# A change to a kernel

A Trainium2 kernel in raw Bass. Each change is traced through the code before it is run; then its result is given, and at the end why.

## The inputs

From the reference program:

~~~python
kernel_name = 'mk_xattn_ffn_d2_seqx_r4_27e445'
~~~

The reference program's inputs, by name, type and shape:

~~~text
x: float32 [4, 512, 256]
ctx_1024: float32 [4, 1601, 256]
mask_Bx1xSxS2_ik1: int32 [4, 1, 512, 1601]
L0_xattn_Wq: float32 [256, 256]
L0_xattn_bq: float32 [256]
L0_xattn_Wk: float32 [256, 256]
L0_xattn_bk: float32 [256]
L0_xattn_Wv: float32 [256, 256]
L0_xattn_bv: float32 [256]
L0_ffn_w_q: float32 [256, 512]
L0_ffn_w_k: float32 [256, 512]
L0_ffn_w_gate: float32 [256, 64]
L0_ffn_value_experts: float32 [8, 8, 256, 64]
L0_ffn_output_experts: float32 [8, 8, 64, 256]
L1_xattn_wq_w: float32 [256, 256]
L1_xattn_wq_b: float32 [256]
L1_xattn_wk_w: float32 [256, 256]
L1_xattn_wk_b: float32 [256]
L1_xattn_wv_w: float32 [256, 256]
L1_xattn_wv_b: float32 [256]
L1_xattn_fo_w: float32 [256, 256]
L1_xattn_fo_b: float32 [256]
L1_ffn_gate_weight: float32 [32, 256]
L1_ffn_gate_up_proj: float32 [32, 384, 256]
L1_ffn_down_proj: float32 [32, 256, 192]
~~~

## The kernel

This version passes the check below. Parts that the changes do not touch are left out, as marked.

~~~python
from contextlib import ExitStack, contextmanager
import numpy as np
import concourse.bass as bass
from concourse import mybir
ALU = mybir.AluOpType
ACT = mybir.ActivationFunctionType
AX_X = mybir.AxisListType.X
F32 = mybir.dt.float32
BF16 = mybir.dt.bfloat16
I32 = mybir.dt.int32
P = 128
NB, S, D = 4, 512, 256
SK = 1601
NT = S // P
# ... lines 15 to 35 left out
ED, KD = 32, 8
# ... lines 37 to 54 left out
class Build:
# ... lines 56 to 58 left out
    def sb(self, ctx, name, shape, dt=F32):
        return ctx.enter_context(self.nc.sbuf_tensor(name, shape, dt))
# ... lines 61 to 110 left out
def norm_part_gpsimd(g, n, part, r):
    m = n.memory
    t = (slice(0, NT - 1), slice(NT - 1, NT))[part]
    g.wait_ge(n.aggr, NT * r + (NT - 1, NT)[part])
    g.tensor_scalar(m.var[:, t], m.mv[:, t, 1], EPS, None, ALU.add).then_inc(n.var, 1)
    g.wait_ge(n.var, 2 * r + part + 1)
    g.tensor_tensor(m.rstd[:, t], m.var[:, t], m.minus_half[:, t], ALU.pow).then_inc(n.rstd, 1)
def norm_tensor(pe, k, n, xn, bank=0):
    for t in range(NT):
        pe.wait_ge(n.normed, t + 1)
        for c in range(NC):
            mm = pe.transpose(k.ps[:, bank + c, t * P:(t + 1) * P], xn[:, t, c * P:(c + 1) * P], k.ident[:, :])
    mm.then_inc(n.turned, 1)
def turned_scalar(act, k, n, xT, bank=0):
    act.wait_ge(n.turned, 1)
    k.nc.scalar.copy(xT[:, 0, :], k.ps[:, bank, :]).then_inc(n.xT_a, 1)
def turned_vector(v, k, n, xT, bank=0):
    v.wait_ge(n.turned, 1)
    v.tensor_copy(xT[:, 1, :], k.ps[:, bank + 1, :]).then_inc(n.xT_v, 1)
def turned_wait(eng, n):
    eng.wait_ge(n.xT_a, 1)
    eng.wait_ge(n.xT_v, 1)
def setup(k, A):
    nc = k.nc
    ones_done, sel_done, loaded, eps_done = (k.sem(x) for x in ("set_zero", "set_sel", "set_weights", "set_eps"))
    numbered = k.sem("set_numbers")
    with nc.Block(no_gpsimd_drain=True) as block:
        @block.gpsimd
        def _(g):
            number = k.xr[:, :, TOKEN:ROW].bitcast(I32)
            for half in range(2):
                g.iota(number[half * P // 2:(half + 1) * P // 2], pattern=[[1, NT], [0, 1]], base=SPARE,
                       channel_multiplier=NT).then_inc(numbered, 1)
                g.wait_ge(numbered, half + 1)
            g.iota(k.token[:, :], pattern=[[P, NT]], base=0, channel_multiplier=1).then_inc(numbered, 1)
            g.wait_ge(numbered, 3)
            g.memset(k.ident[:, :], 0.0).then_inc(ones_done, 1)
            g.memset(k.identb[:, :], 0.0).then_inc(ones_done, 1)
            g.memset(k.causal[:, :], 0.0).then_inc(ones_done, 1)
            g.memset(k.sel[:, :, :], 0.0).then_inc(ones_done, 1)
            g.memset(k.onesb[:, :], 1.0).then_inc(ones_done, 1)
            g.memset(k.before[:, :], 0.0).then_inc(ones_done, 1)
            g.wait_ge(ones_done, 6)
            g.affine_select(out=k.before[:, :], in_=k.before[:, :], compare_op=ALU.is_ge, fill=1.0, base=0,
                            pattern=[[-1, P]], channel_multiplier=1).then_inc(sel_done, 1)
            for m in (k.ident, k.identb):
                g.affine_select(out=m[:, :], in_=m[:, :], compare_op=ALU.not_equal, fill=1.0, base=0,
                                pattern=[[-1, P]], channel_multiplier=1).then_inc(sel_done, 1)
            g.affine_select(out=k.causal[:, :], in_=k.causal[:, :], compare_op=ALU.is_ge, fill=MASKED, base=0,
                            pattern=[[-1, P]], channel_multiplier=1).then_inc(sel_done, 1)
            for part in range(3):
                g.wait_ge(sel_done, 4 + part)
                v = k.sel[:, :, :].rearrange("p e (a i) -> p e a i", a=2)
                g.affine_select(out=v, in_=v, compare_op=ALU.not_equal, fill=1.0, base=-EB * part,
                                pattern=[[-1, EB], [-3 * EB, 2], [0, DB]], channel_multiplier=1).then_inc(sel_done, 1)
            g.wait_ge(sel_done, 7)
        @block.vector
        def _(v):
            v.memset(k.xr[:, :, 0:TOKEN], 0.0).then_inc(eps_done, 1)
            for m in k.norm_memory.values():
                v.memset(m.minus_half[:, :], -0.5).then_inc(eps_done, 1)
            for e in range(EB):
                v.memset(k.desc[:, e:e + 1], float(EB - e)).then_inc(eps_done, 1)
            v.memset(k.gp[:, :, :], 0.0).then_inc(eps_done, 1)
            for e in range(ED):
                v.memset(k.base[:, e:e + 1], float(NSLOT - CAP * e)).then_inc(eps_done, 1)
            v.memset(k.carry[:, :], 0.0).then_inc(eps_done, 1)
        @block.sync
        def _(sp):
            weights = list(k.weights(A))
            for i, (dst, src) in enumerate(weights[:FIRST_WEIGHTS]):
                sp.dma_start(dst, src).then_inc(loaded, 16)
                if i == 0:
                    for c in range(NC):
                        sp.dma_start(k.ctxTA[:, c], A["ctxT"][0, c * P:(c + 1) * P]).then_inc(k.ld_ctxT, 16)
            sp.dma_start(k.xx[0][:, :, :], A["x"][0].rearrange("(t p) d -> p t d", p=P)).then_inc(k.ld_x, 16)
            k.late_weights = weights[FIRST_WEIGHTS:]
            sp.wait_ge(loaded, 16 * FIRST_WEIGHTS)
def scatter_row(g, k, i, t, done):
    j = t * KD + i
# ... lines 191 to 199 stand in the diff
        self.n = NormSems(k, "nd", f"{name}_nd")
        (self.l_mm, self.l_top, self.l_sub, self.exped, self.top8, self.out8, self.picked, self.den, self.rden,
         self.weight, self.counted, self.pos_done, self.carried, self.shifted, self.placed, self.keyed, self.sorted,
         self.slotted, self.token, self.moved, self.kept) = (
            k.sem(f"{name}_{x}") for x in (
                "l_mm", "l_top", "l_sub", "exped", "top8", "out8", "picked", "den", "rden", "weight", "counted",
                "pos", "carried", "shifted", "placed", "keyed", "sorted", "slotted", "token", "moved", "kept"))
        self.x = k.xr[:, :, 0:D]
        self.xT = k.sb(own, f"{name}_xT", [P, NC, S]) if xT is None else xT
        self.lmax = k.sb(own, f"{name}_lmax", [P, NT])
        self.dn = k.sb(own, f"{name}_dn", [P, 2, NT])
        self.best = k.sb(own, f"{name}_best", [P, NT, KD])
        self.selb = k.sb(own, f"{name}_selb", [P, NT, ED], BF16)
        self.nearest = k.sb(own, f"{name}_nearest", [P, NT, KD])
        self.logit, self.e, self.rest, self.pos, self.far, self.place, self.key = (
            k.sb(own, f"{name}_{x}", [P, NT, ED]) for x in ("logit", "e", "rest", "pos", "far", "place", "key"))
    def keep(self, sp, b):
        sp.dma_start(self.k.total[S * b:S * (b + 1)].rearrange("(t p) d -> p t d", p=P), self.x).then_inc(self.kept, 16)
    def logits(self, pe, bank):
        k = self.k
        for t in range(NT):
            for c in range(NC):
                mm = pe.matmul(k.ps[:, bank, t * ED:(t + 1) * ED], self.xT[:, c, t * P:(t + 1) * P], k.wgD[:, c, :],
                               start=c == 0, stop=c == NC - 1)
        mm.then_inc(self.l_mm, 1)
    def shift(self, v, bank, r=0):
        ps = self.k.ps[:, bank, 0:NT * ED].rearrange("p (t e) -> p t e", e=ED)
        v.wait_ge(self.l_mm, r + 1)
        v.tensor_reduce(self.lmax[:, :], ps, AX_X, ALU.max).then_inc(self.l_top, 1)
        v.wait_ge(self.l_top, r + 1)
        v.tensor_tensor(self.logit[:, :, :], ps, self.lmax[:, :].unsqueeze(2).to_broadcast([P, NT, ED]),
                        ALU.subtract).then_inc(self.l_sub, 1)
    def exponentials(self, act, r=0):
        act.wait_ge(self.l_sub, r + 1)
        self.k.nc.scalar.activation(self.e[:, :, :], self.logit[:, :, :], ACT.Exp).then_inc(self.exped, 1)
    def choose(self, v, r=0):
        k = self.k
        v.wait_ge(self.exped, r + 1)
        for t in range(NT):
            v.max(self.best[:, t, :], self.e[:, t, :]).then_inc(self.top8, 1)
        for t in range(NT):
            v.wait_ge(self.top8, NT * r + t + 1)
            v.match_replace(self.rest[:, t, :], self.best[:, t, :], self.e[:, t, :], -1.0).then_inc(self.out8, 1)
        v.wait_ge(self.out8, NT * (r + 1))
        v.tensor_scalar(self.selb[:, :, :], self.rest[:, :, :], 0.0, None, ALU.is_lt).then_inc(self.picked, 1)
        v.tensor_reduce(self.dn[:, 0, :], self.best[:, :, :], AX_X, ALU.add).then_inc(self.den, 1)
        v.wait_ge(self.den, r + 1)
        v.reciprocal(self.dn[:, 1, :], self.dn[:, 0, :]).then_inc(self.rden, 1)
        v.wait_ge(self.rden, r + 1)
        v.tensor_tensor(k.xr[:, :, WEIGHT:TOKEN], self.e[:, :, :], self.dn[:, 1, :].unsqueeze(2).to_broadcast([P, NT, ED]),
                        ALU.mult).then_inc(self.weight, 1)
    def counts(self, pe, bank, r=0):
        k = self.k
        at = lambda t: k.ps[:, bank, (NT + t) * ED:(NT + t + 1) * ED]
        pe.wait_ge(self.picked, r + 1)
        for t in range(NT + 1):
            for i in range(min(t, NT)):
                mm = pe.matmul(at(t), k.onesb[:, :], self.selb[:, i, :], start=i == 0, stop=t == NT and i == NT - 1)
            if t < NT:
                mm = pe.matmul(at(t), k.before[:, :], self.selb[:, t, :], start=t == 0, stop=True)
        mm.then_inc(self.counted, 1)
    def places(self, v, bank, r=0):
        k = self.k
        wide = [P, NT, ED]
        v.wait_ge(self.counted, r + 1)
        ps = k.ps[:, bank, NT * ED:2 * NT * ED].rearrange("p (t e) -> p t e", e=ED)
        v.tensor_tensor(self.pos[:, :, :], ps, k.carry[:, :].unsqueeze(1).to_broadcast(wide), ALU.add).then_inc(self.pos_done, 1)
        v.wait_ge(self.pos_done, r + 1)
        v.tensor_tensor(k.carry[:, :], k.carry[:, :], k.ps[:, bank, 2 * NT * ED:(2 * NT + 1) * ED], ALU.add).then_inc(self.carried, 1)
        v.tensor_tensor(self.far[:, :, :], k.base[:, :].unsqueeze(1).to_broadcast(wide), self.pos[:, :, :],
                        ALU.subtract).then_inc(self.shifted, 1)
        v.wait_ge(self.shifted, r + 1)
        v.scalar_tensor_tensor(self.place[:, :, :], self.pos[:, :, :], float(CAP), self.far[:, :, :], ALU.is_lt,
                               ALU.mult).then_inc(self.placed, 1)
        v.wait_ge(self.placed, r + 1)
        v.scalar_tensor_tensor(self.key[:, :, :], self.rest[:, :, :], 0.0, self.place[:, :, :], ALU.is_lt,
                               ALU.mult).then_inc(self.keyed, 1)
        v.wait_ge(self.keyed, r + 1)
        for t in range(NT):
            v.max(self.nearest[:, t, :], self.key[:, t, :]).then_inc(self.sorted, 1)
# ... lines 280 to 1403 left out
    banks, before, masks, jobs, count, whole = [], [], [], {}, {"act": 0, "dve": 0}, set()
# ... lines 1405 to 1459 left out
def attention_c(k, A):
# ... lines 1461 to 1483 left out
        _, _, _, reader, before, all_of_it = JOBS[name]
        eng.wait_ge((freed_a, freed_v)[reader == "v"], before + (reads or all_of_it))
    with ExitStack() as own:
# ... lines 1487 to 1615 left out
        def _(g):
# ... lines 1617 to 1657 left out
            def scatters(b, first, n):
                for j in range(first, first + n):
                    scatter_row(g, k, j // NT, j % NT, k.scattered)
            def beside(b, a, i):
                if i == 5:
                    values_of(NG * b + a + 1)
                if b >= 1:
# ... lines 1665 to 1671 left out
                    if (a, i) == (2, 2):
                        g.wait_ge(r.slotted, b)
                        g.wait_ge(k.scattered, 16 * (ZFILL + NB + 2) + 16 * NT * KD * (b - 1))
# ... lines 1675 to 1925 left out
        def _(v):
# ... lines 1927 to 1965 left out
            def finish(b, half):
                filled_by(v, ("f", b, half))
                v.wait_ge(xb_done, b + 1)
                if half == 0:
                    v.wait_ge(k.scattered, 16 * (ZFILL + NB + 2) + 16 * NT * KD * b)
# ... lines 1971 to 2002 left out
                        head(b + 1)
                    if g == 1 and u == 17 and b >= 1:
                        r.shift(v, bank_of(("logits", b - 1)), b - 1)
                    if g == 1 and u == 20 and b >= 1:
                        r.choose(v, b - 1)
                    if g == 1 and u == 26 and b >= 1:
                        r.places(v, bank_of(("counts", b - 1)), b - 1)
                if G + 1 < NGB:
                    split_maxima(G + 1)
                    maxima_rows(G + 1)
            for u in range(GH * NKT * (NGB - 1), GH * NKT * NGB):
                i, h = divmod(u - GH * NKT * (NGB - 1), GH)
                if MASKS[u][0] == "dve":
                    bank_free(v, FREE[u])
                    v.tensor_copy(ps[0:KW[i], BANKS[u], :], maskT[0:KW[i], i, :]).then_inc(mask_v, 1)
                if (i, h) == (3, 3):
                    outputs(NGB - 2)
            outputs(NGB - 1)
            v.wait_ge(xb_done, NB)
            v.wait_ge(r.n.normed, NT * (NB - 1))
            for t in range(NT + 1):
                if t < NT:
                    v.wait_ge(f_last, t // 2 + 1)
                    v.tensor_tensor(k.xl[:, t, :], ps[:, LAST + t // 2, t % 2 * D:(t % 2 + 1) * D], xb[:, (NB - 1) % 2, t, :], ALU.add).then_inc(x_last, 1)
                if t >= 1:
                    v.wait_ge(x_last, t)
                    v.bn_stats(r.n.memory.stats[:, t - 1, :], k.xl[:, t - 1, :]).then_inc(r.n.stats, 1)
            for t in range(NT):
                v.wait_ge(r.n.stats, NT * (NB - 1) + t + 1)
                v.bn_aggr(r.n.memory.mv[:, t, :], r.n.memory.stats[:, t, :]).then_inc(r.n.aggr, 1)
def experts(k, A, out):
    nc, ps = k.nc, k.ps
    ld_w = [k.sem(f"e_ld_w{i}") for i in range(NW)]
    ld = [k.sem(f"e_ld{i}") for i in range(NE)]
    ld_sum = [k.sem(f"e_ld_sum{b}") for b in range(NB)]
    (r_turned, r_ev, turned, bT_ev, g_mm, u_mm, silu, h_done, d_mm, o_ev, copied, summed, warm) = (
        k.sem("e_" + x) for x in ("r_turned", "r_ev", "turned", "bT_ev", "g_mm", "u_mm", "silu", "h", "d_mm", "o_ev",
                                  "copied", "summed", "warm"))
    F2 = FD - P
    ROUTED = 16 * (ZFILL + NB + 2) + 16 * NT * KD * (NB - 1)
    HALF = [e % 2 for e in range(ED)]
    BEFORE = [e // 2 for e in range(ED)]
    COMING = [min(ED, PRE + e) for e in range(ED + 1)]
    LOGIT, XT = 5, 6
    TURN, GATE, UP, OUT = 0, 2, 4, ((6, 7), (1, 5))
    with ExitStack() as own:
        r = Route(k, own, "r")
        turns = r.xT[:, :, :].rearrange("p c s -> p (c s)").rearrange("p (a c s) -> p a c s", a=2, c=NC)
        at, n = 2 * NC * FD, 2 * NC * FD + 2 * D
        w = k.sb(own, "e_w", [P, NW - KEPT - 4, n])
        ring = k.we + [m[:, i * n:(i + 1) * n] for m in (k.masks, k.keys0) for i in range(2)]
        ring += [w[:, i] for i in range(NW - KEPT - 4)]
        def weights(e):
            return ring[e % NW]
        def up(e):
            return weights(e)[:, 0:at].rearrange("p (c n) -> p c n", c=NC)
        def down(e, j):
            return weights(e)[:, at + j * D:at + (j + 1) * D]
        buf = k.sb(own, "e_buf", [P, NE, 2, ROW])
        cuts = [0, 2 * NC * CAP, 4 * NC * CAP, 4 * NC * CAP + 2 * CAP, 4 * NC * CAP + 2 * CAP + 2 * P]
        bT, sg, hT, hT2 = (k.raw[:, i:j] for i, j in zip(cuts, cuts[1:]))
        bT = bT.rearrange("p (a c s) -> p a c s", a=2, c=NC)
        sg = sg.rearrange("p (a i s) -> p a i s", a=2, i=2)
        hT = hT.rearrange("p (a s) -> p a s", a=2)
        hT2 = hT2.rearrange("p (a s) -> p a s", a=2)
        o = k.sb(own, "e_o", [P, NO, 2, D])
        sums = k.sb(own, "e_sums", [P, 2, NB, NT, D])
        scrap = k.sb(own, "e_scrap", [P, 1])
        block = own.enter_context(nc.Block())
        def landed(eng, e):
            eng.wait_ge(k.added[HALF[e]], 32 * (BEFORE[e] + 1))
        @block.gpsimd
        def _(g):
            m = r.n.memory
            g.tensor_scalar(m.var[:, :], m.mv[:, :, 1], EPS, None, ALU.add).then_inc(r.n.var, 1)
            g.wait_ge(r.n.var, 1)
            g.tensor_tensor(m.rstd[:, :], m.var[:, :], m.minus_half[:, :], ALU.pow).then_inc(r.n.rstd, 1)
            g.wait_ge(k.scattered, ROUTED)
            r.tokens(g)
            g.wait_ge(r.slotted, 1)
# ... lines 2083 to 2089 stand in the diff
                if BEFORE[e]:
                    g.wait_ge(k.added[HALF[e]], 32 * BEFORE[e])
                for s in range(2):
                    g.indirect_dma_start(out=(k.total, k.odd)[HALF[e]][:, :], out_offset=bass.IndirectOffsetOnAxis(
                        ap=buf[:, e % NE, s, TOKEN:ROW].bitcast(I32), axis=0), in_=o[:, e % NO, s, :], in_offset=None,
                        bounds_check=SPARE + CAP - 1, oob_is_err=True, compute_op=ALU.add).then_inc(k.added[HALF[e]], 16)
        @block.sync
        def _(sp):
            def load_weights(e):
                if e >= NW:
                    sp.wait_ge(d_mm, e - NW + 1)
                sp.dma_start(weights(e), A["D_w"][e]).then_inc(ld_w[e % NW], 16)
            sp.dma_start(k.total[S * (NB - 1):S * NB].rearrange("(t p) d -> p t d", p=P), k.xl[:, :, :]).then_inc(r.kept, 16)
            for e in range(KEPT, COMING[0]):
                load_weights(e)
            sp.wait_ge(k.scattered, ROUTED)
            for e in range(ED):
                if e < KD:
                    sp.wait_ge(k.last[e], 16 * NT)
                if e >= NE:
                    landed(sp, e - NE)
                sp.dma_start(buf[:, e % NE], k.table[e * CAP:(e + 1) * CAP].rearrange("(p s) d -> p s d", p=P)).then_inc(ld[e % NE], 16)
                for i in range(COMING[e], COMING[e + 1]):
                    load_weights(i)
            for half, total in enumerate((k.total, k.odd)):
                sp.wait_ge(k.added[half], 32 * HALF.count(half))
                for b in range(NB):
                    sp.dma_start(sums[:, half, b], total[S * b:S * (b + 1), :].rearrange(
                        "(p t) d -> p t d", p=P)).then_inc(ld_sum[b], 16)
            for b in range(NB):
                sp.wait_ge(summed, b + 1)
                sp.dma_start(out[b].rearrange("(p t) d -> p t d", p=P), sums[:, 0, b]).then_inc(copied, 16)
            sp.wait_ge(copied, 16 * NB)
        @block.tensor
        def _(pe):
            for half in range(2):
                for t in range(2 * half, 2 * half + 2):
                    pe.wait_ge(r.n.normed, t + 1)
                    for c in range(NC):
                        mm = pe.transpose(ps[:, XT + half, c * 2 * P + t % 2 * P:c * 2 * P + (t % 2 + 1) * P],
                                          r.x[:, t, c * P:(c + 1) * P], k.ident[:, :])
                mm.then_inc(r_turned, 1)
            for t in range(NT):
                if t % 2 == 0:
                    pe.wait_ge((r.n.xT_a, r.n.xT_v)[t // 2], 1)
                for c in range(NC):
                    mm = pe.matmul(ps[:, LOGIT, t * ED:(t + 1) * ED], turns[:, t // 2, c, t % 2 * P:(t % 2 + 1) * P],
                                   k.wgD[:, c, :], start=c == 0, stop=c == NC - 1)
            mm.then_inc(r.l_mm, 1)
            r.counts(pe, LOGIT)
            def turn(e):
                pe.wait_ge(ld[e % NE], 16 * (e // NE + 1))
                if e >= 1:
                    pe.wait_ge(bT_ev, e)
                for c in range(NC):
                    for s in range(2):
                        mm = pe.transpose(ps[:, TURN, c * CAP + s * P:c * CAP + (s + 1) * P],
                                          buf[:, e % NE, s, c * P:(c + 1) * P], k.ident[:, :])
                mm.then_inc(turned, 1)
            def out_of(e):
                pe.wait_ge(h_done, 3 * (e + 1))
                if e >= 2:
                    pe.wait_ge(o_ev, 2 * (e - 1))
                for s in range(2):
                    pe.matmul(ps[:, OUT[e % 2][s], 0:D], hT[:, e % 2, s * P:(s + 1) * P], down(e, 0), start=True, stop=False)
                for s in range(2):
                    mm = pe.matmul(ps[:, OUT[e % 2][s], 0:D], hT2[s * F2:(s + 1) * F2, e % 2, :],
                                   down(e, 1)[s * F2:(s + 1) * F2, :], start=False, stop=True)
                mm.then_inc(d_mm, 1)
            turn(0)
            pe.wait_ge(k.loaded_late, 16 * (3 + KEPT))
            for e in range(ED):
                if e >= KEPT:
                    pe.wait_ge(ld_w[e % NW], 16 * (e // NW + (e % NW >= KEPT)))
                pe.wait_ge(bT_ev, e + 1)
                if e >= 2:
                    pe.wait_ge(h_done, 3 * (e - 1))
                for bank, half, cols, done in ((GATE + e % 2, 0, 0, None), (GATE + e % 2, 1, 2 * P, g_mm), (UP, 0, P, u_mm)):
                    if done is u_mm and e >= 1:
                        pe.wait_ge(h_done, 3 * (e - 1) + 1)
# ... lines 2170 to 2172 left out
                    if done:
                        mm.then_inc(done, 1)
# ... lines 2175 to 2227 left out
class Row(Build):
    def __init__(self, nc, ctx):
# ... lines 2230 to 2251 left out
        self.before = sb("before", [P, P], BF16)
# ... lines 2253 to 2255 left out
        self.slot = sb("slot", [P, NT * KD], I32)
# ... lines 2257 to 2273 left out
        self.last = [ctx.enter_context(nc.semaphore(f"last{i}")) for i in range(KD)]
# ... lines 2275 to 2377 left out
~~~

## The check

Each version is built for the chip and then run in the instruction-level simulator with its race detector on. The run must end, and the outputs must be finite and agree with the reference within bounds. A version can fail by a data race, a semaphore race, a deadlock, NaN or inf, wrong values, a read of memory that it has not written, or a refusal by the build. The simulator fills memory that was never written with NaN and refuses most reads of bytes that still belong to an earlier tile.

## Change 1, to the kernel above

~~~diff
--- before.py
+++ after.py
@@ -191,9 +191,6 @@
     g.indirect_dma_start(out=k.table[:, :], out_offset=bass.IndirectOffsetOnAxis(
         ap=k.slot[:, j:j + 1], axis=0), in_=k.xr[:, t, :], in_offset=None,
         bounds_check=NSLOT - 1, oob_is_err=False).then_inc(done, 16)
-def scatter_rows(g, k, choice, done):
-    for t in range(NT):
-        scatter_row(g, k, choice, t, done)
 class Route:
     def __init__(self, k, own, name, xT=None):
         self.k = k
@@ -2083,7 +2080,11 @@
             g.wait_ge(r.weight, 1)
             g.wait_ge(r.n.normed, NT)
             for i in range(KD):
-                scatter_rows(g, k, i, k.last[i])
+                scatter_row(g, k, i, 0, k.last[i])
+                if i >= 1:
+                    g.wait_ge(k.last[i - 1], 16 * NT)
+                for t in range(1, NT):
+                    scatter_row(g, k, i, t, k.last[i])
             g.wait_ge(r.kept, 16)
             for e in range(ED):
                 g.wait_ge(o_ev, 2 * (e + 1))
~~~

### Trace

1. The diff, hunk by hunk.
   - Hunk 1 deletes the module function `scatter_rows`. It touches no buffer.
   - Hunk 2, in the gpsimd block of `experts`, replaces the call per choice `i` by `scatter_row(g, k, i, 0, k.last[i])`, a new `g.wait_ge(k.last[i - 1], 16 * NT)` for i >= 1, and a loop over t = 1..3. It touches `k.slot`, `k.xr`, `k.table` and semaphores `k.last[0..7]`.

2. Are the same scatters still issued? NT = 512 // 128 = 4 and KD = 8. `scatter_row` uses `j = t * KD + i`.
   - i = 0: j = 0, then 8, 16, 24.
   - i = 3: j = 3, then 11, 19, 27.
   - i = 7: j = 7, then 15, 23, 31.
   
   That is 32 scatters covering columns 0..31 of `k.slot`, shape `[P, NT * KD]`. The old loop issued the same 32 in the same order. Each has the same source `k.xr[:, t, :]`, bounds and increment. Nothing is lost or doubled.

3. Does the new wait reach its value? `k.last[i]` gets 16 from t = 0 and 48 from t = 1..3, total 64 = `16 * NT`.
   - i = 0: no wait, so index -1 is never used. Four scatters raise `last[0]` to 64.
   - i = 1: t = 0 is issued, then the wait needs `last[0]` >= 64. All four of its DMAs were issued earlier on gpsimd.
   - i = 4: the wait is on `last[3]`, whose last three scatters were issued in the trip before.
   - i = 7: the wait is on `last[6]`, complete in the same way.
   
   The wait is never on the current `last[i]`, whose remaining 48 would come after it. Each wait therefore depends only on work already issued.

4. Can a cycle pass through another engine? The scatters need `r.slotted`, `r.weight` and `r.n.normed`, all waited before the loop in unchanged lines. Sync runs `sp.wait_ge(k.last[e], 16 * NT)` for e < 8 and reads the table; a scatter in flight needs nothing from sync. For e = 0 sync waits for `last[0]`, as before. For e = 7 it waits for `last[7]`, whose scatters follow the gpsimd wait on `last[6]`. No edge runs back from sync, PE or DVE into the new waits.

5. Could different increments meet the wait? Four DMAs share `last[i]`. The Trainium skill's DMA page warns that a partial count on a shared semaphore does not say which DMA landed. Here 64 is the full total of all four, so no partial subset meets it. The printed creation is one semaphore for each i, with no clear shown. Gpsimd and sync both wait on the same full value, and reading by two waiters consumes nothing.

6. Does the sync read still follow every scatter into its rows? `base` is `NSLOT - CAP * e`, so a lower expert has the larger key. `v.max` sorts descending, so choice i is the i-th lowest expert index of a token among those whose position is below `CAP`. Expert e can occur only at choices 0..e. Sync has waited `last[0]`..`last[e]` before reading `k.table[e * CAP:(e + 1) * CAP]`. For e = 2, choices 0, 1 and 2 are complete. For e >= 8 all eight are complete. The new order of instructions does not alter this: t = 0 of choice i+1 may fly beside choice i, which was allowed before too.

7. Are the sources stable during a longer scatter phase? `k.xr` is written by the norm, `r.weight` and the token numbering; in the last round those are complete or were waited before the loop. Printed PE and DVE lines of `experts` only read `r.x`. Slower gpsimd progress delays the accumulating DMAs, which still wait `r.kept` and `2 * (e + 1)` on `o_ev`. `o_ev` needs table loads that sync makes after `last`; those scatters precede on gpsimd, so no circle forms.

8. Is the deleted name still used? The only printed call was in this loop; `attention_c` defines `scatters`, which calls `scatter_row` directly. Whether omitted lines call it cannot be seen, and no printed line does.

9. Operand legality: `scatter_row` is unchanged and t stays within 0..3; the wait is an ordinary one on gpsimd. No storage grows.

10. Weighing: the riskiest change is the gpsimd wait on `last[i - 1]`, placed between two scatters. It is closed by all four increments of the previous choice having been issued in the preceding trip. The edit only adds order. The remaining doubt is an unseen caller of `scatter_rows`. The forecast is that the version passes.

Verdict before the run: it passes the check (chance of passing: 95 in 100).

### Result

The version passed the check. It also gave the right result on a Trainium2 chip.

## Why change 1 passed

A near version failed with a semaphore race:

~~~text
SemaphoreRace: Pool (I-18355) waits for semaphore $103 last0 >= 48, which can be met by Pool (I-18343) (incremented it to 16), Pool (I-18346) (incremented it to 32), Pool (I-18349) (incremented it to 48) and also by Pool (I-18346) (incremented it to 32), Pool (I-18349) (incremented it to 48), Pool (I-18352) (incremented it to 64): on hardware the wait may pass after either.
~~~

From that version to this one:

~~~diff
--- before.py
+++ after.py
@@ -192,7 +192,4 @@
         ap=k.slot[:, j:j + 1], axis=0), in_=k.xr[:, t, :], in_offset=None,
         bounds_check=NSLOT - 1, oob_is_err=False).then_inc(done, 16)
-def scatter_rows(g, k, choice, done):
-    for t in range(NT):
-        scatter_row(g, k, choice, t, done)
 class Route:
     def __init__(self, k, own, name, xT=None):
@@ -2084,7 +2081,9 @@
             g.wait_ge(r.n.normed, NT)
             for i in range(KD):
-                scatter_rows(g, k, i, k.last[i])
-                if i + 1 < KD:
-                    g.wait_ge(k.last[i], 16 * (NT - 1))
+                scatter_row(g, k, i, 0, k.last[i])
+                if i >= 1:
+                    g.wait_ge(k.last[i - 1], 16 * NT)
+                for t in range(1, NT):
+                    scatter_row(g, k, i, t, k.last[i])
             g.wait_ge(r.kept, 16)
             for e in range(ED):
~~~

The risk is a wait on a semaphore that several outstanding DMAs share. `scatter_row` adds 16 on completion, and four scatters (t = 0..3) share `k.last[i]`, so its total is 64.

The near version issued all four and then ran `g.wait_ge(k.last[i], 16 * (NT - 1))`, which is 48. Its message says that `last0 >= 48` can be met by I-18343, I-18346 and I-18349, and also by I-18346, I-18349 and I-18352. Any three of the four may complete first, so the wait does not say which scatter has landed.

This version waits with `g.wait_ge(k.last[i - 1], 16 * NT)`. The value 64 is the whole total, so only all four together meet it. The next choice's t = 0 scatter, issued ahead of that wait, increments `k.last[i]`, a different semaphore, and cannot fill the count. The wait cannot hang either, because every increment of `k.last[i - 1]` was issued in the previous trip.

The rule is in the message and matches the skill page on DMA: DMAs in flight on one semaphore, with no order between their increments, leave an intermediate value ambiguous. Sync's `sp.wait_ge(k.last[e], 16 * NT)` also takes the full total.

The trace in hindsight. Step 5 decided it: "64 is the full total of all four, so no partial subset meets it". Step 3 rightly closes the hang.

Step 4 is false in a detail. It says of `last[7]` "whose scatters follow the gpsimd wait on `last[6]`". The t = 0 scatter of choice 7 is issued before that wait; only t = 1, 2 and 3 follow it. No cycle arises either way.

Step 7 speaks of "Printed PE and DVE lines of `experts`", but the DVE block there is left out, so its DVE half rests on unseen lines. The build and run settle the doubt of step 8 about a remaining caller of `scatter_rows` on the built path. The simulator pass and the separate correct chip result agree with step 10.

To carry over. When a wait is added among DMAs that share a semaphore, add up every increment that can be in flight on it at that point. A wait for less than that total does not identify which DMAs completed, unless the increments it leaves out are ordered after those it counts; a wait for the full total, with every increment already issued, does.
